# A change to a kernel

A Trainium2 kernel in raw Bass. Each change is traced through the code before it is run; then its result is given, and at the end why.

## The inputs

From the reference program:

~~~python
kernel_name = 'mk_gps_d1_gnn_r8_794c06'
~~~

The reference program's inputs, by name, type and shape:

~~~text
x: float32 [6250, 256]
src: int32 [100000]
dst: int32 [100000]
edge_attr_16: float32 [100000, 16]
edge_attr_4: float32 [100000, 4]
L0_gnn_W_n: float32 [256, 256]
L0_gnn_attn_l: float32 [8, 32, 4]
L0_gnn_attn_r: float32 [8, 32, 4]
L0_gnn_attn_m: float32 [8, 16, 4]
L0_mix_w_qkv: float32 [1536, 256]
L0_mix_w_out: float32 [256, 512]
L0_mix_b_out: float32 [256]
L0_ffn_router_w: float32 [8, 256]
L0_ffn_w1: float32 [8, 682, 256]
L0_ffn_w2: float32 [8, 256, 682]
L0_ffn_w3: float32 [8, 682, 256]
~~~

## The kernel

This version passes the check below. Parts that the changes do not touch are left out, as marked.

~~~python
from contextlib import ExitStack
import numpy as np
import concourse.bass as bass
from concourse import mybir
P = 128
F32 = mybir.dt.float32
I32 = mybir.dt.int32
ALU = mybir.AluOpType
ACT = mybir.ActivationFunctionType
AX = mybir.AxisListType
ds = bass.ds
NODES, DIM = 6250, 256
EDGES, EPRO, TYPES = 100000, 16, 4
GHEADS, GDIM = 8, 32
MHEADS, MDIM = 8, 64
INNER = MHEADS * MDIM
EXPERTS, HID = 8, 682
# ... lines 18 to 20 left out
NT = 2 * -(-NODES // (2 * P))
NP = NT * P
KC = DIM // P
ET = 7
GROUP = ET * P
NG = 4 * -(-EDGES // (4 * GROUP))
EP = NG * GROUP
NBUF = 4
HT = GHEADS * TYPES
ROW = DIM + HT
AGG = DIM + GHEADS
# ... lines 32 to 37 stand in the diff
    table = nc.dram_tensor("node_table", [NP, ROW], F32).ap()
    er_table = nc.dram_tensor("right_scores", [NP, HT], F32).ap()
    pens_d = nc.dram_tensor("chain_penalties", [NG + 2, 4 * P], F32).ap()
    agg_d = nc.dram_tensor("aggregate", [NP, AGG], F32).ap()
    with ExitStack() as ctx:
        ident = ctx.enter_context(nc.sbuf_tensor("ident", [P, P], F32))
        iota_row = ctx.enter_context(nc.sbuf_tensor("iota_row", [P, P], F32))
        iota_col = ctx.enter_context(nc.sbuf_tensor("iota_col", [P, 1], F32))
        zeros = ctx.enter_context(nc.sbuf_tensor("zeros", [P, 512], F32))
        eps_col = ctx.enter_context(nc.sbuf_tensor("eps_col", [P, 1], F32))
        mix = ctx.enter_context(nc.sbuf_tensor("mix_matrix", [P, KC, DIM], F32))
        constants(nc, ident, iota_row, iota_col, zeros, eps_col)
        project_nodes(nc, x, w_n, w_nT, attn_lr, ident, eps_col, zeros, xnT_d, table, er_table, agg_d)
# ... lines 51 to 57 stand in the diff
        with eng.Fori(1, count) as i:
            body(i)
    return run
def tools(nc, ctx, tag):
    def sb(name, shape, dt=F32):
        return ctx.enter_context(nc.sbuf_tensor(f"{tag}_{name}", shape, dt))
    def ps(name):
        return ctx.enter_context(nc.psum_tensor(f"{tag}_{name}", [P, 512], F32))
    taken = []
    ctx.callback(lambda: (nc.clear_and_free_semaphores(taken), nc.all_engine_barrier()))
    def sem(name):
        taken.append(nc.alloc_semaphore(f"{tag}_{name}"))
        return taken[-1]
    passed = sem("passed")
    def hold(eng):
        eng.sem_inc(passed, 1)
    def sems(name, n=2):
        return [sem(f"{name}{j}") for j in range(n)]
    return sb, ps, sem, sems, hold
def constants(nc, ident, iota_row, iota_col, zeros, eps_col):
    with ExitStack() as ctx:
        sb, ps, sem, sems, hold = tools(nc, ctx, "const")
        row_i, col_i = sb("row_i", [P, P], I32), sb("col_i", [P, 1], I32)
        blank, counted = sem("blank"), sem("counted")
        block = ctx.enter_context(nc.Block())
        @block.gpsimd
        def _(pool):
            pool.memset(zeros[:, :], 0.0)
            pool.memset(eps_col[:, :], EPS)
            pool.memset(ident[:, :], 0.0).then_inc(blank, 1)
            pool.iota(row_i[:, :], [[1, P]], base=0, channel_multiplier=0).then_inc(counted, 1)
            pool.iota(col_i[:, :], [[1, 1]], base=0, channel_multiplier=1).then_inc(counted, 1)
            pool.wait_ge(blank, 1)
            pool.affine_select(out=ident[:, :], in_=ident[:, :], compare_op=ALU.not_equal, fill=1.0,
                               base=0, pattern=[[-1, P]], channel_multiplier=1)
        @block.vector
        def _(dve):
            dve.wait_ge(counted, 2)
            dve.tensor_copy(iota_row[:, :], row_i[:, :])
            dve.tensor_copy(iota_col[:, :], col_i[:, :])
def project_nodes(nc, x, w_n, w_nT, attn_lr, ident, eps_col, zeros, xnT_d, table, er_table, agg_d):
    WID = DIM + 2 * HT
    with ExitStack() as ctx:
        sb, ps, sem, sems, hold = tools(nc, ctx, "proj")
        wn_T, lr = sb("wnT", [P, KC, DIM]), sb("lr", [P, KC, 2 * HT])
        wcat = sb("wcat", [P, KC, WID])
        xt, xn = sb("x", [P, 2, DIM]), sb("xn", [P, 2, DIM])
        stats, mv = sb("stats", [P, 2, 6]), sb("mv", [P, 2, 2])
        sd, rs = sb("sd", [P, 2]), sb("rs", [P, 2])
        xT, proj = sb("xT", [P, 2, KC, P]), sb("proj", [P, 2, WID])
        pT, pP = [ps("T0"), ps("T1")], [ps("P0"), ps("P1")]
        weights_in, scores_folded, wcat_ready = sem("weights_in"), sem("scores_folded"), sem("wcat_ready")
        x_in, stats_ok, mv_ok, sd_ok, rs_ok, xn_ok, turned, xT_ok, projected, proj_ok, stored = (
            sems(n) for n in ("x_in", "stats", "mv", "sd", "rs", "xn", "turned", "xT", "projected", "proj_ok", "stored"))
        cleared = sem("cleared")
        block = ctx.enter_context(nc.Block())
        @block.sync
        def _(sp):
# ... lines 116 to 118 left out
            for t in range(NT):
                sp.dma_start(agg_d[t * P:(t + 1) * P, :], zeros[:, 0:AGG]).then_inc(cleared, 16)
            @turns(sp, NT // 2)
            def _(i):
                for b in range(2):
                    t = 2 * i + b
                    sp.wait_ge(xn_ok[b], i)
                    hold(sp)
                    sp.dma_start(xt[:, b, :], x[ds(t * P, P), :]).then_inc(x_in[b], 16)
            sp.wait_ge(cleared, 16 * NT)
        @block.gpsimd
        def _(pool):
            @turns(pool, NT // 2)
            def _(i):
                for b in range(2):
                    t = 2 * i + b
                    pool.wait_ge(xT_ok[b], i + 1)
                    pool.dma_start(xnT_d[ds(t, 1), :, :].rearrange("o p n -> (o p) n"),
                                   xT[:, b, :, :].rearrange("p k n -> p (k n)")).then_inc(stored[b], 16)
                    pool.wait_ge(proj_ok[b], i + 1)
                    pool.dma_start(table[ds(t * P, P), :], proj[:, b, 0:ROW]).then_inc(stored[b], 16)
                    pool.dma_start(er_table[ds(t * P, P), :], proj[:, b, ROW:WID]).then_inc(stored[b], 16)
            for b in range(2):
                pool.wait_ge(stored[b], 48 * (NT // 2))
# ... lines 143 to 166 left out
        def _(act):
            @turns(act, NT // 2)
            def _(i):
                for b in range(2):
                    t = 2 * i + b
                    act.wait_ge(mv_ok[b], i + 1)
                    act.activation(sd[:, b:b + 1], mv[:, b, 1:2], ACT.Sqrt, bias=eps_col[:, 0:1]).then_inc(sd_ok[b], 1)
                    act.wait_ge(turned[b], i + 1)
                    act.wait_ge(stored[b], 48 * i)
                    act.activation(xT[:, b, :, :].rearrange("p k n -> p (k n)"), pT[b][:, 0:KC * P],
                                   ACT.Copy).then_inc(xT_ok[b], 1)
        @block.tensor
        def _(pe):
            pe.wait_ge(weights_in, 48)
            for m in range(KC):
                for k in range(KC):
                    last = pe.matmul(pP[0][:, m * 2 * HT:(m + 1) * 2 * HT], wn_T[:, k, m * P:(m + 1) * P],
# ... lines 184 to 187 left out
            def _(i):
                for b in range(2):
# ... lines 190 to 192 left out
                    for k in range(KC):
                        last = pe.transpose(pT[b][:, k * P:(k + 1) * P], xn[:, b, k * P:(k + 1) * P], ident[:, :])
# ... lines 195 to 206 left out
        sb, ps, sem, sems, hold = tools(nc, ctx, "mix")
        wkv, wmean = sb("wkv", [P, KC, KV]), sb("wmean", [P, KC * GROUPS])
        wq, wo = sb("wq", [P, PAIRS, DIM]), sb("wo", [P, PAIRS, DIM])
        xT = sb("xT", [P, 2, KC * P])
# ... lines 211 to 221 left out
        block = ctx.enter_context(nc.Block())
        @block.sync
        def _(sp):
            sp.dma_start(wkv[:, :, :], w_kvT.rearrange("(k p) n -> p k n", p=P)).then_inc(weights_in, 16)
            sp.dma_start(wq[:, :, :], w_q.rearrange("(k p) n -> p k n", p=P)).then_inc(weights_in, 16)
            sp.dma_start(wo[:, :, :], w_oT.rearrange("(k p) n -> p k n", p=P)).then_inc(weights_in, 16)
            @turns(sp, NT // 2)
            def _(i):
                for b in range(2):
                    t = 2 * i + b
                    sp.wait_ge(kv_ok[b], i)
                    hold(sp)
                    sp.dma_start(xT[:, b, :], xnT_d[ds(t, 1), :, :].rearrange("o p n -> (o p) n")).then_inc(xT_in[b], 16)
# ... lines 235 to 278 left out
            def _(i):
                for b in range(2):
                    t = 2 * i + b
                    act.wait_ge(kv_ok[b], i + 1)
                    act.wait_ge(var_ok[b], i)
                    for h in range(2):
                        act.activation(sq[:, b, h * INNER:(h + 1) * INNER], pkv[b][h][:, :], ACT.Square).then_inc(sq_ok[b], 1)
                    act.wait_ge(dots_ok[b], i)
                    act.activation(vc[:, b, :], pkv[b][1][:, :], ACT.Copy).then_inc(vc_ok[b], 1)
                    act.wait_ge(var_ok[b], i + 1)
                    act.activation(sd[:, b, :], var[:, b, :], ACT.Sqrt, bias=eps_col[:, 0:1],
                                   scale=1.0 / MDIM).then_inc(sd_ok[b], 1)
# ... lines 291 to 329 left out
def edges(nc, src, dst, dst_first, dst_last, dst_head, dst_tail, dst_before, dst_after, dst_cols, mask, epro, attn_m,
          ident, iota_row, iota_col, zeros, table, er_table, pens_d, agg_d):
    GA = NG + 2
    H, TT = GHEADS, TYPES
    with ExitStack() as ctx:
        sb, ps, sem, sems, hold = tools(nc, ctx, "edge")
# ... lines 336 to 345 left out
        dstb, oht, oh = sb("dstb", [P, 2, GROUP], I32), sb("oht", [P, 2, GROUP]), sb("oh", [P, 2, ET, P])
# ... lines 347 to 357 left out
        pB = ps("B")
# ... lines 359 to 361 left out
        group_in, oht_ok, oh_ok, r_done, z_ok, zm_ok, s_ok, e_ok, f_ok, b_ok, m_ok, tails_up = (
            sems(n) for n in ("group_in", "oht", "oh", "r_done", "z", "zm", "s", "e", "f", "b", "m", "tails_up"))
        seed_ok, rscan_ok, lscan_ok, c_ok, d_ok, cd_up, uc_ok, ud_ok, m2_ok, m3_ok, q_ok, fd_ok, fac_ok, cs_ok = (
            sems(n) for n in ("seed", "rscan", "lscan", "c", "d", "cd_up", "uc", "ud", "m2", "m3", "q", "fd", "fac", "cs"))
        penx_ok, osum_ok, stored, carry_up = (sems(n) for n in ("penx", "osum", "stored", "carry_up"))
# ... lines 367 to 369 left out
        block = ctx.enter_context(nc.Block())
# ... lines 371 to 400 left out
            def _(i):
                for b in range(4):
                    g, c, u = 4 * i + b, b % 2, 2 * i + b // 2
                    w = sp.value_load(dst_first[0:1, ds(g, 1)], min_val=0, max_val=NP - P)
                    sp.wait_ge(osum_ok[c], u + 1)
                    hold(sp)
                    sp.wait_ge(stored[1 - c], 16 * (2 * i + (b + 1) // 2))
                    hold(sp)
                    sp.dma_start(agg_d[ds(w, P), :], osum[:, c, :]).then_inc(stored[c], 16)
                    load(g + 2, c, u + 1)
# ... lines 411 to 417 left out
            def _(i):
                for b in range(4):
                    g = 4 * i + b
                    pool.wait_ge(out_done[b], i)
                    pool.tensor_copy(idx[:, b, :], src_all[:, ds(g, 1), :].rearrange("p o t -> p (o t)")).then_inc(idx_ok[b], 1)
                    pool.wait_ge(idx_ok[b], i + 1)
                    hold(pool)
                    for t in range(ET):
                        pool.indirect_dma_start(G[:, b, t, :], None, table, bass.IndirectOffsetOnAxis(idx[:, b, t:t + 1], 0)
                                                ).then_inc(gathered[b], 16)
        @block.vector
        def _(dve):
            dve.wait_ge(indices_in, 64)
            n = 0
            def then(ins):
                nonlocal n
                n += 1
                ins.then_inc(pre, 1)
                dve.wait_ge(pre, n)
# ... lines 437 to 472 left out
            def _(i):
                for b in range(4):
# ... lines 475 to 531 left out
                    dve.tensor_tensor(cs[:, c, 0:DIM].rearrange("p (h d) -> p h d", h=H), pC[0:1, 0:DIM].rearrange("p (h d) -> p h d", h=H),
                                      fac[:, c, :].rearrange("p (h o) -> p h o", o=1).to_broadcast([1, H, GDIM]), ALU.mult).then_inc(cs_ok[c], 1)
                    dve.tensor_tensor(cs[:, c, DIM:AGG], pC[0:1, DIM:AGG], fac[:, c, :], ALU.mult).then_inc(cs_ok[c], 1)
                    dve.wait_ge(p_ok[b], i + 1)
                    g4 = G[:, b, :, 0:DIM].rearrange("p t (h d) -> p t h d", h=H)
                    dve.tensor_tensor(g4, g4, G[:, b, :, DIM:AGG].rearrange("p t (h o) -> p t h o", o=1)
                                      .to_broadcast([P, ET, H, GDIM]), ALU.mult).then_inc(msg_ok[b], 1)
        @block.scalar
        def _(act):
            act.wait_ge(ready, 1)
            @turns(act, NG // 4)
            def _(i):
                for b in range(4):
                    g, c, u = 4 * i + b, b % 2, 2 * i + b // 2
                    act.wait_ge(b_ok[c], u)
                    for k, a in enumerate((pen_prev, pen_next)):
                        act.activation(penx[:, c, k, :].rearrange("p (h t) -> p h t", h=H), a[:, ds(g, 1), :].to_broadcast([P, H, ET]),
                                       ACT.Copy).then_inc(penx_ok[c], 1)
# ... lines 550 to 558 left out
                    act.wait_ge(stored[c], 16 * u)
                    act.wait_ge(carry_up[c], u + c)
                    act.activation(osum[:, c, :], pO[c][:, 0:AGG], ACT.Copy).then_inc(osum_ok[c], 1)
        @block.tensor
        def _(pe):
            pe.wait_ge(ready, 1)
            pe.wait_ge(small_in, 32)
            def scores(c, u):
# ... lines 567 to 569 left out
                for t in range(ET):
                    o = pR[c][:, t * HT:(t + 1) * HT]
                    pe.matmul(o, ep[:, c, t * P:(t + 1) * P], am[:, :], start=True, stop=False)
                    last = pe.matmul(o, oht[:, c, t * P:(t + 1) * P], erw[:, c, :], start=False, stop=True)
                last.then_inc(r_done[c], 1)
            pe.matmul(pC[0:1, 0:AGG], zeros[:, 0:1], zeros[:, 0:AGG], start=True, stop=True).then_inc(carry_up[1], 1)
            scores(0, 0)
            @turns(pe, NG // 4)
            def _(i):
                for b in range(4):
                    g, c, u = 4 * i + b, b % 2, 2 * i + b // 2
                    ends = [a[:, c, :].rearrange("p (h t) -> p h t", h=H) for a in (f1, b1)]
# ... lines 582 to 586 left out
                    pe.transpose(pA[c][0:H, P:2 * P], ends[1][:, :, 0], ident[:, :]).then_inc(tails_up[c], 1)
# ... lines 588 to 593 left out
                    pe.transpose(pB[:, c * 2 * H + H:c * 2 * H + 2 * H], dd[:, c, :], ident[0:H, 0:H]).then_inc(cd_up[c], 1)
                    scores(1 - c, 2 * i + (b + 1) // 2)
                    pe.wait_ge(msg_ok[b], i + 1)
                    pe.wait_ge(oh_ok[c], u + 1)
                    pe.wait_ge(osum_ok[c], u)
                    for t in range(ET):
                        pe.matmul(pO[c][:, 0:AGG], oh[:, c, t, :], G[:, b, t, 0:AGG], start=(t == 0), stop=False)
                    pe.wait_ge(cs_ok[c], 2 * u + 2)
# ... lines 602 to 616 stand in the diff
        xt, ag, xT = sb("x", [P, 2, DIM]), sb("agg", [P, 2, AGG]), sb("xT", [P, 2, KC * P])
        bias, rw, iota8 = sb("bias", [P, DIM]), sb("rw", [P, KC, E]), sb("iota8", [P, E])
        iota8_i = sb("iota8_i", [P, E], I32)
        den, rden, gr, x2 = sb("den", [P, 2, GHEADS]), sb("rden", [P, 2, GHEADS]), sb("gr", [P, 2, DIM]), sb("x2", [P, 2, DIM])
        xa, xb = sb("xa", [P, 2, DIM]), sb("xb", [P, 2, DIM])
        stats, mv, sd, rs = sb("stats", [P, 2, 6]), sb("mv", [P, 2, 2]), sb("sd", [P, 2]), sb("rs", [P, 2])
        xn, xT2 = sb("xn", [P, 2, DIM]), sb("xT2", [P, 2, KC * P])
        lg, top, nm, pr, sm, rsm = sb("lg", [P, 2, E]), sb("top", [P, 2, E]), sb("nm", [P, 2]), sb("pr", [P, 2, E]), sb("sm", [P, 2]), sb("rsm", [P, 2])
        topi, topf = sb("topi", [P, 2, E], mybir.dt.uint32), sb("topf", [P, 2, E])
        oh = sb("oh", [P, 2, 2, E])
        prn, tp, dn, rdn, gt = sb("prn", [P, 2, E]), sb("tp", [P, 2, E]), sb("dn", [P, 2]), sb("rdn", [P, 2]), sb("gt", [P, 2, E])
        pm, pT, pl = [ps("m0"), ps("m1")], [ps("T0"), ps("T1")], [ps("l0"), ps("l1")]
        const_in, counted, iota_ok = sem("const_in"), sem("counted"), sem("iota_ok")
# ... lines 630 to 636 stand in the diff
            sp.dma_start(bias[:, :], b_out.to_broadcast([P, DIM])).then_inc(const_in, 16)
            sp.dma_start(rw[:, :, :], router.rearrange("(k p) e -> p k e", p=P)).then_inc(const_in, 16)
            @turns(sp, NT // 2)
            def _(i):
                for b in range(2):
                    t = 2 * i + b
                    sp.wait_ge(x2_ok[b], i)
                    hold(sp)
                    sp.dma_start(xt[:, b, :], x[ds(t * P, P), :]).then_inc(tile_in[b], 16)
                    sp.dma_start(ag[:, b, :], agg_d[ds(t * P, P), :]).then_inc(tile_in[b], 16)
                    sp.dma_start(xT[:, b, :], xnT_d[ds(t, 1), :, :].rearrange("o p n -> (o p) n")).then_inc(tile_in[b], 16)
# ... lines 648 to 668 stand in the diff
                for b in range(2):
                    t = 2 * i + b
                    n = 0
                    def then(ins):
                        nonlocal n
                        n += 1
                        ins.then_inc(own[b], 1)
                        dve.wait_ge(own[b], OWN * i + n)
                    col = lambda a: a[:, b:b + 1]
                    dve.wait_ge(tile_in[b], 48 * i + 48)
                    then(dve.tensor_scalar(den[:, b, :], ag[:, b, DIM:AGG], 1e-30, None, ALU.max))
                    then(dve.reciprocal(rden[:, b, :], den[:, b, :]))
                    then(dve.tensor_tensor(gr[:, b, :].rearrange("p (h d) -> p h d", h=GHEADS), ag[:, b, 0:DIM].rearrange("p (h d) -> p h d", h=GHEADS),
                                           rden[:, b, :].rearrange("p (h o) -> p h o", o=1).to_broadcast([P, GHEADS, GDIM]), ALU.mult))
# ... lines 683 to 689 stand in the diff
                    hold(dve)
                    dve.bn_aggr(mv[:, b, :], stats[:, b, :]).then_inc(mv_ok[b], 1)
# ... lines 692 to 697 stand in the diff
                    dve.wait_ge(lg_ok[b], i + 1)
                    hold(dve)
                    then(dve.max(top[:, b, :], lg[:, b, :]))
                    hold(dve)
                    then(dve.max_index(topi[:, b, :], top[:, b, :], lg[:, b, :]))
                    then(dve.tensor_copy(topf[:, b, :], topi[:, b, :]))
                    dve.tensor_scalar(col(nm), top[:, b, 0:1], -1.0, None, ALU.mult).then_inc(nm_ok[b], 1)
                    dve.wait_ge(pr_ok[b], i + 1)
                    then(dve.tensor_reduce(col(sm), pr[:, b, :], AX.X, ALU.add))
                    then(dve.reciprocal(col(rsm), col(sm)))
                    then(dve.tensor_scalar(prn[:, b, :], pr[:, b, :], col(rsm), None, ALU.mult))
# ... lines 709 to 720 stand in the diff
            def _(i):
                for b in range(2):
# ... lines 723 to 735 stand in the diff
                    pe.wait_ge(tile_in[b], 48 * i + 48)
                    pe.wait_ge(x2_ok[b], i)
                    for k in range(KC):
                        last = pe.matmul(pm[b][:, 0:DIM], xT[:, b, k * P:(k + 1) * P], mix[:, k, :], start=(k == 0), stop=(k == KC - 1))
                    last.then_inc(mixed[b], 1)
                    pe.wait_ge(xn_ok[b], i + 1)
                    pe.wait_ge(xT2_ok[b], i)
                    for k in range(KC):
                        last = pe.transpose(pT[b][:, k * P:(k + 1) * P], xn[:, b, k * P:(k + 1) * P], ident[:, :])
                    last.then_inc(turned[b], 1)
                    pe.wait_ge(xT2_ok[b], i + 1)
                    pe.wait_ge(lg_ok[b], i)
# ... lines 748 to 851 stand in the diff
    a = {k: np.asarray(v) for k, v in inputs.items()}
    def rows(v, n):
        return np.concatenate([v, np.zeros((n - v.shape[0],) + v.shape[1:], v.dtype)])
    src = rows(a["src"], EP)
    dst = np.concatenate([a["dst"], np.full(EP - EDGES, NODES, a["dst"].dtype)])
    grouped = dst.reshape(NG, P, ET)
    head, tail = grouped[:, :, 0].reshape(-1), grouped[:, :, -1].reshape(-1)
    before = np.concatenate([np.full(1, -1, dst.dtype), tail[:-1]])
    after = np.concatenate([head[1:], np.full(1, -1, dst.dtype)])
    chain = [rows(v.reshape(NG, P), NG + 2) for v in (head, tail, before, after)]
    first, last = rows(grouped[:, 0, 0], NG + 2)[None], rows(grouped[:, -1, -1], NG + 2)[None]
# ... lines 863 to 876 left out
    w2T = np.zeros((EXPERTS, HP, DIM), np.float32)
    w2T[:, :HID] = a["L0_ffn_w2"].transpose(0, 2, 1)
    arrays = dict(
        x=rows(a["x"], NP), src=src.reshape(NG, P, ET).transpose(1, 0, 2), dst=grouped.transpose(1, 0, 2),
        dst_first=first, dst_last=last, dst_head=chain[0], dst_tail=chain[1], dst_before=chain[2], dst_after=chain[3],
        dst_cols=columns, mask=mask, epro=epro, w_n=a["L0_gnn_W_n"], w_nT=a["L0_gnn_W_n"].T,
        attn_lr=lr.reshape(DIM, 2 * HT), attn_m=attn_m, w_kvT=w_qkv[INNER:].T, w_q=w_qkv[:INNER],
        w_oT=a["L0_mix_w_out"].T, b_out=a["L0_mix_b_out"][None], router=a["L0_ffn_router_w"].T,
        w1T=hidden_columns(a["L0_ffn_w1"]), w3T=hidden_columns(a["L0_ffn_w3"]), w2T=w2T)
# ... lines 886 to 892 stand in the diff
~~~

## The check

Each version is built for the chip and then run in the instruction-level simulator with its race detector on. The run must end, and the outputs must be finite and agree with the reference within bounds. A version can fail by a data race, a semaphore race, a deadlock, NaN or inf, wrong values, a read of memory that it has not written, or a refusal by the build. The simulator fills memory that was never written with NaN and refuses most reads of bytes that still belong to an earlier tile.

## Change 1, to the kernel above

~~~diff
--- before.py
+++ after.py
@@ -32,6 +32,11 @@
 HC = 6
 HW = -(-HID // HC)
 HP = HC * HW
+SENT = DIM + 2
+BLK = 2 * P
+CAP = NP + BLK
+NBLK = 2 * -(-((2 * NODES + EXPERTS * (BLK - 1)) // BLK) // 2)
+TRASH = float(1 << 20)
 def build(nc, x, src, dst, dst_first, dst_last, dst_head, dst_tail, dst_before, dst_after, dst_cols, mask, epro,
           w_n, w_nT, attn_lr, attn_m, w_kvT, w_q, w_oT, b_out, router, w1T, w3T, w2T, out):
     xnT_d = nc.dram_tensor("xn_transposed", [NT, P, KC * P], F32).ap()
@@ -51,7 +56,7 @@
         mix_matrix(nc, xnT_d, w_kvT, w_q, w_oT, zeros, eps_col, mix)
         edges(nc, src, dst, dst_first, dst_last, dst_head, dst_tail, dst_before, dst_after, dst_cols, mask, epro,
               attn_m, ident, iota_row, iota_col, zeros, table, er_table, pens_d, agg_d)
-        feed_forward(nc, x, xnT_d, agg_d, mix, b_out, router, w1T, w3T, w2T, ident, eps_col, out)
+        feed_forward(nc, x, xnT_d, agg_d, mix, b_out, router, w1T, w3T, w2T, ident, eps_col, zeros, out)
 def turns(eng, count):
     def run(body):
         body(0)
@@ -602,15 +607,17 @@
                     pe.matmul(pO[c][:, 0:AGG], e0[:, :], cs[:, c, :], start=False, stop=True).then_inc(out_done[b], 1)
                     pe.wait_ge(osum_ok[c], u + 1)
                     pe.matmul(pC[0:1, 0:AGG], lastc[:, c:c + 1], osum[:, c, :], start=True, stop=True).then_inc(carry_up[c], 1)
-def feed_forward(nc, x, xnT_d, agg_d, mix, b_out, router, w1T, w3T, w2T, ident, eps_col, out):
+def feed_forward(nc, x, xnT_d, agg_d, mix, b_out, router, w1T, w3T, w2T, ident, eps_col, zeros, out):
     E = EXPERTS
     x2_d = nc.dram_tensor("x_after_mixing", [NP, DIM], F32).ap()
-    xT2_d = nc.dram_tensor("xn2_transposed", [NT, P, KC * P], F32).ap()
+    sent_d = nc.dram_tensor("rows_by_expert", [E * CAP + BLK, SENT], F32).ap()
+    y_d = nc.dram_tensor("expert_outputs", [2 * NP, DIM], F32).ap()
     with ExitStack() as outer:
-        gates = outer.enter_context(nc.sbuf_tensor("gates", [P, NT, E], F32))
-        combine(nc, x, xnT_d, agg_d, mix, b_out, router, ident, eps_col, x2_d, xT2_d, gates)
-        experts(nc, x2_d, xT2_d, w1T, w3T, w2T, gates, out)
-def combine(nc, x, xnT_d, agg_d, mix, b_out, router, ident, eps_col, x2_d, xT2_d, gates):
+        counts = outer.enter_context(nc.sbuf_tensor("counts", [P, E], F32))
+        combine(nc, x, xnT_d, agg_d, mix, b_out, router, ident, eps_col, x2_d, sent_d, counts)
+        experts(nc, sent_d, counts, w1T, w3T, w2T, ident, zeros, y_d)
+        finish(nc, x2_d, y_d, out)
+def combine(nc, x, xnT_d, agg_d, mix, b_out, router, ident, eps_col, x2_d, sent_d, counts):
     E = EXPERTS
     with ExitStack() as ctx:
         sb, ps, sem, sems, hold = tools(nc, ctx, "comb")
@@ -630,7 +637,14 @@
         tile_in, mixed, turned, xT2_ok, routed, stored, sd_ok, x2_ok, xn_ok, mv_ok, pr_ok, nm_ok, lg_ok = (
             sems(n) for n in ("tile_in", "mixed", "turned", "xT2", "routed", "stored", "sd", "x2", "xn", "mv", "pr", "nm", "lg"))
         own = sems("own")
-        OWN = 21
+        OWN = 25
+        valid, code, lim, trash = sb("valid", [P, NT]), sb("code", [P, NT, 2], I32), sb("lim", [P, NT]), sb("trash", [P, NT])
+        node_i, ind, pos = sb("node_i", [P, NT], I32), sb("ind", [P, 2, E]), sb("pos", [P, 2, E])
+        nxt, upper, ones = sb("nxt", [P, 2, E]), sb("upper", [P, P]), sb("ones", [P, P])
+        pick, slot, slot_i = sb("pick", [P, 2, 2, E]), sb("slot", [P, 2, 2]), sb("slot_i", [P, 2, 2], I32)
+        oh2, rows = sb("oh2", [P, 2, 2, E]), sb("rows", [P, 2, 2, SENT])
+        ind_ok, ranked, pos_ok, slot_ok, sent, rows_ok = (sems(n) for n in ("ind", "ranked", "pos", "slot", "sent", "rows"))
+        tri, consts = sem("tri"), sem("consts")
         block = ctx.enter_context(nc.Block())
         @block.sync
         def _(sp):
@@ -648,21 +662,39 @@
         @block.gpsimd
         def _(pool):
             pool.iota(iota8_i[:, :], [[1, E]], base=0, channel_multiplier=0).then_inc(counted, 1)
+            pool.iota(node_i[:, :], [[P, NT]], base=0, channel_multiplier=1).then_inc(counted, 1)
+            pool.iota(code[:, :, :], [[2 * P, NT], [1, 2]], base=0, channel_multiplier=2).then_inc(counted, 1)
+            pool.memset(ones[:, :], 1.0).then_inc(counted, 1)
+            pool.memset(upper[:, :], 1.0).then_inc(tri, 1)
+            pool.wait_ge(tri, 1)
+            pool.affine_select(out=upper[:, :], in_=upper[:, :], compare_op=ALU.is_gt, fill=0.0,
+                               base=0, pattern=[[1, P]], channel_multiplier=-1).then_inc(counted, 1)
             @turns(pool, NT // 2)
             def _(i):
                 for b in range(2):
                     t = 2 * i + b
                     pool.wait_ge(x2_ok[b], i + 1)
                     pool.dma_start(x2_d[ds(t * P, P), :], x2[:, b, :]).then_inc(stored[b], 16)
-                    pool.wait_ge(xT2_ok[b], i + 1)
-                    pool.dma_start(xT2_d[ds(t, 1), :, :].rearrange("o p n -> (o p) n"), xT2[:, b, :]).then_inc(stored[b], 16)
+                    pool.wait_ge(slot_ok[b], i + 1)
+                    pool.wait_ge(rows_ok[b], 3 * i + 3)
+                    hold(pool)
+                    for k in range(2):
+                        pool.indirect_dma_start(sent_d, bass.IndirectOffsetOnAxis(slot_i[:, b, k:k + 1], 0), rows[:, b, k, :], None,
+                                                bounds_check=E * CAP - 1, oob_is_err=False).then_inc(sent[b], 16)
             for b in range(2):
-                pool.wait_ge(stored[b], 32 * (NT // 2))
+                pool.wait_ge(stored[b], 16 * (NT // 2))
+                pool.wait_ge(sent[b], 32 * (NT // 2))
         @block.vector
         def _(dve):
-            dve.wait_ge(counted, 1)
+            dve.wait_ge(counted, 5)
             dve.tensor_copy(iota8[:, :], iota8_i[:, :]).then_inc(iota_ok, 1)
-            dve.wait_ge(iota_ok, 1)
+            dve.tensor_copy(lim[:, :], node_i[:, :]).then_inc(iota_ok, 1)
+            dve.wait_ge(iota_ok, 2)
+            dve.tensor_scalar(valid[:, :], lim[:, :], float(NODES), None, ALU.is_lt).then_inc(iota_ok, 1)
+            dve.tensor_scalar(nxt[:, 0, :], iota8[:, :], float(CAP), None, ALU.mult).then_inc(iota_ok, 1)
+            dve.wait_ge(iota_ok, 4)
+            dve.tensor_scalar(trash[:, :], valid[:, :], -TRASH, TRASH, ALU.mult, ALU.add).then_inc(iota_ok, 1)
+            dve.wait_ge(iota_ok, 5)
             dve.wait_ge(const_in, 32)
             @turns(dve, NT // 2)
             def _(i):
@@ -683,7 +715,7 @@
                     then(dve.tensor_tensor(xa[:, b, :], gr[:, b, :], xt[:, b, :], ALU.add))
                     dve.wait_ge(mixed[b], i + 1)
                     then(dve.tensor_tensor(xb[:, b, :], pm[b][:, 0:DIM], bias[:, :], ALU.add))
-                    dve.wait_ge(stored[b], 32 * i)
+                    dve.wait_ge(stored[b], 16 * i)
                     dve.tensor_tensor(x2[:, b, :], xa[:, b, :], xb[:, b, :], ALU.add).then_inc(x2_ok[b], 1)
                     dve.wait_ge(x2_ok[b], i + 1)
                     then(dve.bn_stats(stats[:, b, :], x2[:, b, :]))
@@ -692,6 +724,7 @@
                     dve.wait_ge(sd_ok[b], i + 1)
                     then(dve.reciprocal(col(rs), col(sd)))
                     dve.wait_ge(turned[b], i)
+                    dve.wait_ge(rows_ok[b], 3 * i)
                     dve.tensor_scalar(xn[:, b, :], x2[:, b, :], mv[:, b, 0:1], col(rs), ALU.subtract, ALU.mult).then_inc(xn_ok[b], 1)
                     dve.wait_ge(routed[b], i + 1)
                     dve.tensor_copy(lg[:, b, :], pl[b][:, 0:E]).then_inc(lg_ok[b], 1)
@@ -709,12 +742,26 @@
                     for k in range(2):
                         then(dve.tensor_scalar(oh[:, b, k, :], iota8[:, :], topf[:, b, k:k + 1], None, ALU.is_equal))
                     then(dve.tensor_tensor(tp[:, b, :], oh[:, b, 0, :], oh[:, b, 1, :], ALU.add))
+                    dve.tensor_scalar(ind[:, b, :], tp[:, b, :], valid[:, ds(t, 1)], None, ALU.mult).then_inc(ind_ok[b], 1)
                     then(dve.tensor_tensor(gt[:, b, :], tp[:, b, :], prn[:, b, :], ALU.mult))
                     then(dve.tensor_reduce(col(dn), gt[:, b, :], AX.X, ALU.add))
                     then(dve.tensor_scalar(col(rdn), col(dn), 1e-9, None, ALU.add))
                     then(dve.reciprocal(col(dn), col(rdn)))
-                    then(dve.tensor_scalar(gates[:, ds(t, 1), :].rearrange("p o e -> p (o e)"), gt[:, b, :], col(dn), None, ALU.mult))
+                    then(dve.tensor_scalar(tp[:, b, :], gt[:, b, :], col(dn), None, ALU.mult))
+                    both = lambda a: a[:, b, :].rearrange("p (o e) -> p o e", o=1).to_broadcast([P, 2, E])
+                    then(dve.tensor_tensor(oh2[:, b, :, :], oh[:, b, :, :], both(tp), ALU.mult))
+                    dve.wait_ge(sent[b], 32 * i)
+                    dve.tensor_reduce(rows[:, b, :, DIM + 1], oh2[:, b, :, :], AX.X, ALU.add).then_inc(rows_ok[b], 1)
+                    dve.tensor_copy(rows[:, b, :, DIM:DIM + 1].bitcast(I32), code[:, ds(t, 1), :].rearrange("p o (k n) -> p (o k) n", n=1)).then_inc(rows_ok[b], 1)
+                    dve.wait_ge(ranked[b], i + 1)
+                    then(dve.tensor_tensor(pos[:, b, :], nxt[:, b, :], pl[b][:, E:2 * E], ALU.add))
+                    dve.tensor_tensor(nxt[:, 1 - b, :], nxt[:, b, :], pl[b][:, 2 * E:3 * E], ALU.add).then_inc(pos_ok[b], 1)
+                    then(dve.tensor_tensor(pick[:, b, :, :], oh[:, b, :, :], both(pos), ALU.mult))
+                    then(dve.tensor_reduce(slot[:, b, :], pick[:, b, :, :], AX.X, ALU.add))
+                    dve.tensor_scalar(slot_i[:, b, :], slot[:, b, :], trash[:, ds(t, 1)], None, ALU.add).then_inc(slot_ok[b], 1)
+                    dve.wait_ge(pos_ok[b], i + 1)
                     assert n == OWN, n
+            dve.tensor_copy(counts[:, :], nxt[:, 0, :]).then_inc(consts, 1)
         @block.scalar
         def _(act):
             @turns(act, NT // 2)
@@ -723,13 +770,17 @@
                     act.wait_ge(mv_ok[b], i + 1)
                     act.activation(sd[:, b:b + 1], mv[:, b, 1:2], ACT.Sqrt, bias=eps_col[:, 0:1]).then_inc(sd_ok[b], 1)
                     act.wait_ge(turned[b], i + 1)
-                    act.wait_ge(stored[b], 32 * i)
+                    act.wait_ge(stored[b], 16 * i)
                     act.activation(xT2[:, b, :], pT[b][:, 0:KC * P], ACT.Copy).then_inc(xT2_ok[b], 1)
+                    act.wait_ge(sent[b], 32 * i)
+                    act.activation(rows[:, b, :, 0:DIM], xn[:, b, :].rearrange("p (o n) -> p o n", o=1).to_broadcast([P, 2, DIM]),
+                                   ACT.Copy).then_inc(rows_ok[b], 1)
                     act.wait_ge(nm_ok[b], i + 1)
                     act.activation(pr[:, b, :], lg[:, b, :], ACT.Exp, bias=nm[:, b:b + 1]).then_inc(pr_ok[b], 1)
         @block.tensor
         def _(pe):
             pe.wait_ge(const_in, 32)
+            pe.wait_ge(counted, 5)
             @turns(pe, NT // 2)
             def _(i):
                 for b in range(2):
@@ -748,104 +799,217 @@
                     for k in range(KC):
                         last = pe.matmul(pl[b][:, 0:E], xT2[:, b, k * P:(k + 1) * P], rw[:, k, :], start=(k == 0), stop=(k == KC - 1))
                     last.then_inc(routed[b], 1)
-def experts(nc, x2_d, xT2_d, w1T, w3T, w2T, gates, out):
-    E, B = EXPERTS, 3 * P
+                    pe.wait_ge(ind_ok[b], i + 1)
+                    pe.wait_ge(pos_ok[b], i)
+                    pe.matmul(pl[b][:, E:2 * E], upper[:, :], ind[:, b, :], start=True, stop=True)
+                    pe.matmul(pl[b][:, 2 * E:3 * E], ones[:, :], ind[:, b, :], start=True, stop=True).then_inc(ranked[b], 1)
+def experts(nc, sent_d, counts, w1T, w3T, w2T, ident, zeros, y_d):
+    E, TB = EXPERTS, BLK // P
     with ExitStack() as ctx:
         sb, ps, sem, sems, hold = tools(nc, ctx, "ffn")
-        w1, w3, w2 = sb("w1", [P, E, KC, HP]), sb("w3", [P, E, KC, HP]), sb("w2", [HW, E, HC, DIM])
-        xT, acc = sb("xT", [P, 2, KC * P]), sb("acc", [P, 2, DIM])
-        s1, h = sb("s1", [HW, 2, B]), sb("h", [HW, 2, 2, B])
-        ph1, ph3, py = [ps("h1a"), ps("h1b")], [ps("h3a"), ps("h3b")], [ps("y0"), ps("y1")]
-        w_in = sem("w_in")
-        tile_in, stored, acc_ok, own = (sems(n) for n in ("tile_in", "stored", "acc", "own"))
-        h_up, s_ok, h_ok, y_up, y_used = (sems(n) for n in ("h_up", "s", "h", "y_up", "y_used"))
+        w1, w3, w2 = sb("w1", [P, 2, KC, HP]), sb("w3", [P, 2, KC, HP]), sb("w2", [HW, 2, HC, DIM])
+        xr, xT, y = sb("xr", [P, 2, TB, SENT]), sb("xT", [P, 2, KC, BLK]), sb("y", [P, 2, TB, DIM])
+        s1, h = sb("s1", [HW, 2, 2, BLK]), sb("h", [HW, 3, 2, BLK])
+        J = NP // BLK
+        filler = sb("filler", [P, TB, SENT])
+        cap_i, cap_f, cnt, step_i, step_f = sb("cap_i", [1, E], I32), sb("cap_f", [1, E]), sb("cnt", [1, E]), sb("step_i", [1, J], I32), sb("step_f", [1, J])
+        more, nblk, ends = sb("more", [1, E, J]), sb("nblk", [1, E]), sb("ends", [1, E])
+        blk_i, blk_f = sb("blk_i", [1, NBLK], I32), sb("blk_f", [1, NBLK])
+        past, which, took, start = sb("past", [1, NBLK, E]), sb("which", [1, NBLK]), sb("took", [1, NBLK, E]), sb("start", [1, NBLK])
+        row_f, row0, ex_f = sb("row_f", [1, NBLK]), sb("row0", [1, NBLK]), sb("ex_f", [1, NBLK])
+        tab, fill_i, fill_f = sb("tab", [1, 2, NBLK], I32), sb("fill_i", [1, E], I32), sb("fill_f", [1, E])
+        ph1, ph3, py, pT = [ps("h1a"), ps("h1b")], [ps("h3a"), ps("h3b")], [ps("ya"), ps("yb")], [ps("Ta"), ps("Tb")]
+        counted, own, table_ok, filled = sem("counted"), sem("own"), sem("table_ok"), sem("filled")
+        w_in, x_in, turned, xT_ok, y_up, y_ok, stored = (sems(n) for n in ("w_in", "x_in", "turned", "xT", "y_up", "y", "stored"))
+        h_up, s_ok = sems("h_up"), sems("s")
+        h_ok = sems("h", 3)
+        y_used = sem("y_used")
         block = ctx.enter_context(nc.Block())
+        @block.gpsimd
+        def _(pool):
+            pool.iota(cap_i[:, :], [[CAP, E]], base=0, channel_multiplier=0).then_inc(counted, 1)
+            pool.iota(step_i[:, :], [[BLK, J]], base=0, channel_multiplier=0).then_inc(counted, 1)
+            pool.iota(blk_i[:, :], [[1, NBLK]], base=0, channel_multiplier=0).then_inc(counted, 1)
+            pool.iota(filler[:, :, DIM:DIM + 1].bitcast(I32), [[0, TB], [0, 1]], base=2 * NP, channel_multiplier=0).then_inc(counted, 1)
+            @turns(pool, NBLK // 2)
+            def _(i):
+                for b in range(2):
+                    pool.wait_ge(y_ok[b], TB * i + TB)
+                    hold(pool)
+                    for tt in range(TB):
+                        pool.indirect_dma_start(y_d, bass.IndirectOffsetOnAxis(xr[:, b, tt, DIM:DIM + 1].bitcast(I32), 0),
+                                                y[:, b, tt, :], None, bounds_check=2 * NODES - 1, oob_is_err=False).then_inc(stored[b], 16)
+            for b in range(2):
+                pool.wait_ge(stored[b], 16 * TB * (NBLK // 2))
+        @block.vector
+        def _(dve):
+            n = 0
+            def then(ins, sem=own):
+                nonlocal n
+                n += 1
+                ins.then_inc(own, 1)
+                dve.wait_ge(own, n)
+            dve.wait_ge(counted, 4)
+            then(dve.memset(filler[:, :, 0:DIM], 0.0))
+            then(dve.memset(filler[:, :, DIM + 1:SENT], 0.0))
+            then(dve.tensor_copy(cap_f[:, :], cap_i[:, :]))
+            then(dve.tensor_copy(step_f[:, :], step_i[:, :]))
+            then(dve.tensor_copy(blk_f[:, :], blk_i[:, :]))
+            then(dve.tensor_copy(fill_i[:, :], counts[0:1, :]))
+            then(dve.tensor_tensor(cnt[:, :], counts[0:1, :], cap_f[:, :], ALU.subtract))
+            then(dve.tensor_tensor(more[:, :, :], cnt[:, :].rearrange("p (e o) -> p e o", o=1).to_broadcast([1, E, J]),
+                                   step_f[:, :].rearrange("p (o j) -> p o j", o=1).to_broadcast([1, E, J]), ALU.is_gt))
+            then(dve.tensor_reduce(nblk[:, :], more[:, :, :], AX.X, ALU.add))
+            then(dve.tensor_copy(ends[:, :], nblk[:, :]))
+            for e in range(1, E):
+                then(dve.tensor_tensor(ends[:, e:e + 1], ends[:, e:e + 1], ends[:, e - 1:e], ALU.add))
+            then(dve.tensor_tensor(past[:, :, :], blk_f[:, :].rearrange("p (s o) -> p s o", o=1).to_broadcast([1, NBLK, E]),
+                                   ends[:, :].rearrange("p (o e) -> p o e", o=1).to_broadcast([1, NBLK, E]), ALU.is_ge))
+            then(dve.tensor_reduce(which[:, :], past[:, :, :], AX.X, ALU.add))
+            then(dve.tensor_tensor(took[:, :, :], past[:, :, :], nblk[:, :].rearrange("p (o e) -> p o e", o=1).to_broadcast([1, NBLK, E]), ALU.mult))
+            then(dve.tensor_reduce(start[:, :], took[:, :, :], AX.X, ALU.add))
+            then(dve.tensor_tensor(row0[:, :], blk_f[:, :], start[:, :], ALU.subtract))
+            then(dve.tensor_scalar(row0[:, :], row0[:, :], float(BLK), None, ALU.mult))
+            then(dve.scalar_tensor_tensor(row_f[:, :], which[:, :], float(CAP), row0[:, :], ALU.mult, ALU.add))
+            then(dve.tensor_scalar(tab[:, 0, :], row_f[:, :], float(E * CAP), None, ALU.min))
+            then(dve.tensor_scalar(tab[:, 1, :], which[:, :], float(E - 1), None, ALU.min))
+            dve.sem_inc(table_ok, 1)
+            @turns(dve, NBLK // 2)
+            def _(i):
+                for b in range(2):
+                    s = 2 * i + b
+                    for g in range(3):
+                        q = (3 * b + g) % 2
+                        nq = 3 * i + (3 * b + g) // 2
+                        dve.wait_ge(s_ok[q], nq + 1)
+                        dve.wait_ge(y_up[1 - b], TB * i + TB * b)
+                        dve.tensor_tensor(h[:, g, :, :].rearrange("p c n -> p (c n)"), s1[:, q, :, :].rearrange("p c n -> p (c n)"),
+                                          ph3[q][0:HW, :], ALU.mult).then_inc(h_ok[g], 1)
+                    dve.wait_ge(stored[b], 16 * TB * i)
+                    dve.wait_ge(y_up[b], TB * i + TB)
+                    for tt in range(TB):
+                        dve.tensor_scalar(y[:, b, tt, :], py[tt][:, 0:DIM], xr[:, b, tt, DIM + 1:SENT], None, ALU.mult).then_inc(y_ok[b], 1)
         @block.sync
         def _(sp):
+            sp.wait_ge(table_ok, 1)
             for e in range(E):
-                sp.dma_start(w1[:, e, :, :], w1T[e].rearrange("(k p) n -> p k n", p=P)).then_inc(w_in, 16)
-                sp.dma_start(w3[:, e, :, :], w3T[e].rearrange("(k p) n -> p k n", p=P)).then_inc(w_in, 16)
-                sp.dma_start(w2[:, e, :, :], w2T[e].rearrange("(k p) n -> p k n", p=HW)).then_inc(w_in, 16)
-            @turns(sp, NT // 2)
-            def _(i):
-                for b in range(2):
-                    t = 2 * i + b
-                    sp.wait_ge(stored[b], 16 * i)
+                r0 = sp.value_load(fill_i[0:1, e:e + 1], min_val=0, max_val=E * CAP - BLK)
+                sp.dma_start(sent_d[ds(r0, BLK), :].rearrange("(t p) n -> p t n", p=P), filler[:, :, :]).then_inc(filled, 16)
+            sp.dma_start(sent_d[E * CAP:E * CAP + BLK, :].rearrange("(t p) n -> p t n", p=P), filler[:, :, :]).then_inc(filled, 16)
+            sp.wait_ge(filled, 16 * (E + 1))
+            @turns(sp, NBLK // 2)
+            def _(i):
+                for b in range(2):
+                    s = 2 * i + b
+                    r0 = sp.value_load(tab[0:1, 0, ds(s, 1)], min_val=0, max_val=E * CAP)
+                    ex = sp.value_load(tab[0:1, 1, ds(s, 1)], min_val=0, max_val=E - 1)
+                    sp.wait_ge(stored[b], 16 * TB * i)
                     hold(sp)
-                    sp.dma_start(xT[:, b, :], xT2_d[ds(t, 1), :, :].rearrange("o p n -> (o p) n")).then_inc(tile_in[b], 16)
-                    sp.dma_start(acc[:, b, :], x2_d[ds(t * P, P), :]).then_inc(tile_in[b], 16)
-        @block.gpsimd
-        def _(pool):
-            @turns(pool, NT // 2)
-            def _(i):
-                for b in range(2):
-                    t = 2 * i + b
-                    pool.wait_ge(acc_ok[b], E * (i + 1))
-                    pool.dma_start(out[ds(t * P, P), :], acc[:, b, :]).then_inc(stored[b], 16)
-            for b in range(2):
-                pool.wait_ge(stored[b], 16 * (NT // 2))
+                    sp.dma_start(xr[:, b, :, :], sent_d[ds(r0, BLK), :].rearrange("(t p) n -> p t n", p=P)).then_inc(x_in[b], 16)
+                    sp.wait_ge(y_up[b], TB * i)
+                    hold(sp)
+                    for w, wT in ((w1, w1T), (w3, w3T)):
+                        sp.dma_start(w[:, b, :, :], wT[ds(ex, 1), :, :].rearrange("o (k p) n -> p (o k) n", p=P)).then_inc(w_in[b], 16)
+                    sp.dma_start(w2[:, b, :, :], w2T[ds(ex, 1), :, :].rearrange("o (k p) n -> p (o k) n", p=HW)).then_inc(w_in[b], 16)
+        @block.scalar
+        def _(act):
+            def transposed(i, b):
+                act.wait_ge(turned[b], i + 1)
+                act.wait_ge(h_up[1 - b if False else b], 0)
+                act.activation(xT[:, b, :, :].rearrange("p k n -> p (k n)"), pT[b][:, :], ACT.Copy).then_inc(xT_ok[b], 1)
+            @turns(act, NBLK // 2)
+            def _(i):
+                for b in range(2):
+                    transposed(i, b)
+                    for g in range(3):
+                        q = (3 * b + g) % 2
+                        nq = 3 * i + (3 * b + g) // 2
+                        act.wait_ge(h_up[q], nq + 1)
+                        if g == 0:
+                            act.wait_ge(h_ok[1 - b if False else 0], 2 * i + b) if False else None
+                        act.activation(s1[:, q, :, :].rearrange("p c n -> p (c n)"), ph1[q][0:HW, :], ACT.Silu).then_inc(s_ok[q], 1)
         @block.tensor
         def _(pe):
-            pe.wait_ge(w_in, 48 * E)
-            @turns(pe, NT // 2)
-            def _(i):
-                for b in range(2):
-                    pe.wait_ge(tile_in[b], 32 * i + 32)
-                    for e in range(E):
-                        step = (2 * i + b) * E + e
-                        for f in range(2):
-                            pe.wait_ge(h_ok[f], step)
-                            for w, p in ((w1, ph1), (w3, ph3)):
-                                for m in range(3):
-                                    for k in range(KC):
-                                        c0 = (3 * f + m) * HW
-                                        last = pe.matmul(p[f][0:HW, m * P:(m + 1) * P], w[:, e, k, c0:c0 + HW], xT[:, b, k * P:(k + 1) * P],
-                                                         start=(k == 0), stop=(k == KC - 1))
-                            last.then_inc(h_up[f], 1)
-                        y = e % 2
-                        pe.wait_ge(y_used[y], (2 * i + b) * (E // 2) + e // 2)
-                        for f in range(2):
-                            pe.wait_ge(h_ok[f], step + 1)
-                            for m in range(3):
-                                last = pe.matmul(py[y][:, 0:DIM], h[:, y, f, m * P:(m + 1) * P], w2[:, e, 3 * f + m, :],
-                                                 start=(f == 0 and m == 0), stop=(f == 1 and m == 2))
-                        last.then_inc(y_up[y], 1)
+            def transposes(i, b):
+                pe.wait_ge(x_in[b], 16 * i + 16)
+                pe.wait_ge(xT_ok[b], i)
+                for k in range(KC):
+                    for tt in range(TB):
+                        last = pe.transpose(pT[b][:, k * BLK + tt * P:k * BLK + (tt + 1) * P], xr[:, b, tt, k * P:(k + 1) * P], ident[:, :])
+                last.then_inc(turned[b], 1)
+            def hidden(i, b, g):
+                q = (3 * b + g) % 2
+                if q == 0:
+                    pe.wait_ge(h_ok[(g + 1) % 3], 2 * i + b - (0 if g >= 2 else 0)) if False else None
+                for w, p in ((w1, ph1), (w3, ph3)):
+                    for m in range(2):
+                        for k in range(KC):
+                            c0 = (2 * g + m) * HW
+                            last = pe.matmul(p[q][0:HW, m * BLK:(m + 1) * BLK], w[:, b, k, c0:c0 + HW], xT[:, b, k, :],
+                                             start=(k == 0), stop=(k == KC - 1))
+                last.then_inc(h_up[q], 1)
+            def outputs(s, b, g):
+                pe.wait_ge(h_ok[g], s + 1)
+                for tt in range(TB):
+                    for m in range(2):
+                        last = pe.matmul(py[tt][:, 0:DIM], h[:, g, m, tt * P:(tt + 1) * P], w2[:, b, 2 * g + m, :],
+                                         start=(g == 0 and m == 0), stop=(g == 2 and m == 1))
+                    if g == 2:
+                        last.then_inc(y_up[b], 1)
+            transposes(0, 0)
+            @turns(pe, NBLK // 2)
+            def _(i):
+                for b in range(2):
+                    s = 2 * i + b
+                    pe.wait_ge(w_in[b], 48 * i + 48)
+                    pe.wait_ge(xT_ok[b], i + 1)
+                    pe.wait_ge(h_ok[1], s)
+                    hidden(i, b, 0)
+                    pe.wait_ge(h_ok[2], s)
+                    hidden(i, b, 1)
+                    pe.wait_ge(y_ok[1 - b], TB * (i + b))
+                    outputs(s, b, 0)
+                    hidden(i, b, 2)
+                    outputs(s, b, 1)
+                    if b == 0:
+                        transposes(i, 1)
+                    else:
+                        transposes(i + 1, 0)
+                    outputs(s, b, 2)
+def finish(nc, x2_d, y_d, out):
+    W = 4
+    whole = NODES // (W * P)
+    spans = [(r, min(P, NODES - r)) for r in range(whole * W * P, NODES, P)]
+    with ExitStack() as ctx:
+        sb, ps, sem, sems, hold = tools(nc, ctx, "fin")
+        xt, yt, ys = sb("x", [P, 2, W, DIM]), sb("y", [P, 2, W, 2, DIM]), sb("ys", [P, 2, W, DIM])
+        tile_in, sum_ok, done, stored = (sems(n) for n in ("tile_in", "sum", "done", "stored"))
+        block = ctx.enter_context(nc.Block())
+        steps = [(j * W * P, W, P) for j in range(whole)] + [(r, 1, n) for r, n in spans]
+        @block.sync
+        def _(sp):
+            for j, (r, w, n) in enumerate(steps):
+                b = j % 2
+                sp.wait_ge(stored[b], 16 * (j // 2))
+                sp.dma_start(xt[0:n, b, 0:w, :], x2_d[r:r + w * n, :].rearrange("(p w) d -> p w d", w=w)).then_inc(tile_in[b], 16)
+                sp.dma_start(yt[0:n, b, 0:w, :, :], y_d[2 * r:2 * (r + w * n), :].rearrange("(p w k) d -> p w k d", w=w, k=2)).then_inc(tile_in[b], 16)
+        @block.vector
+        def _(dve):
+            for j, (r, w, n) in enumerate(steps):
+                b = j % 2
+                dve.wait_ge(tile_in[b], 32 * (j // 2) + 32)
+                dve.wait_ge(stored[b], 16 * (j // 2))
+                dve.tensor_tensor(ys[0:n, b, 0:w, :], yt[0:n, b, 0:w, 0, :], yt[0:n, b, 0:w, 1, :], ALU.add).then_inc(sum_ok[b], 1)
+                dve.wait_ge(sum_ok[b], j // 2 + 1)
+                dve.tensor_tensor(ys[0:n, b, 0:w, :], ys[0:n, b, 0:w, :], xt[0:n, b, 0:w, :], ALU.add).then_inc(done[b], 1)
         @block.scalar
         def _(act):
-            @turns(act, NT // 2)
-            def _(i):
-                for b in range(2):
-                    for e in range(E):
-                        step = (2 * i + b) * E + e
-                        for f in range(2):
-                            act.wait_ge(h_up[f], step + 1)
-                            act.wait_ge(h_ok[f], step)
-                            act.activation(s1[:, f, :], ph1[f][0:HW, 0:B], ACT.Silu).then_inc(s_ok[f], 1)
-        @block.vector
-        def _(dve):
-            @turns(dve, NT // 2)
-            def _(i):
-                for b in range(2):
-                    t = 2 * i + b
-                    dve.wait_ge(tile_in[b], 32 * i + 32)
-                    def add_y(e):
-                        y = e % 2
-                        dve.wait_ge(y_up[y], (2 * i + b) * (E // 2) + e // 2 + 1)
-                        if e:
-                            dve.wait_ge(acc_ok[b], E * i + e)
-                        dve.scalar_tensor_tensor(acc[:, b, :], py[y][:, 0:DIM], gates[:, ds(t, 1), e:e + 1].rearrange("p o e -> p (o e)"), acc[:, b, :],
-                                                 ALU.mult, ALU.add).then_inc(acc_ok[b], 1)
-                        dve.wait_ge(acc_ok[b], E * i + e + 1)
-                        dve.sem_inc(y_used[y], 1)
-                    for e in range(E):
-                        step = (2 * i + b) * E + e
-                        for f in range(2):
-                            dve.wait_ge(s_ok[f], step + 1)
-                            dve.tensor_tensor(h[:, e % 2, f, :], s1[:, f, :], ph3[f][0:HW, 0:B], ALU.mult).then_inc(h_ok[f], 1)
-                        if e:
-                            add_y(e - 1)
-                    add_y(E - 1)
-_OUT = (NODES, DIM)
+            for j, (r, w, n) in enumerate(steps):
+                b = j % 2
+                act.wait_ge(done[b], j // 2 + 1)
+                act.dma_start(out[r:r + w * n, :].rearrange("(p w) d -> p w d", w=w), ys[0:n, b, 0:w, :]).then_inc(stored[b], 16)
+            for b in range(2):
+                act.wait_ge(stored[b], 16 * ((len(steps) + 1 - b) // 2))
 def kernel(**inputs):
     import concourse.bacc as bacc
     from concourse.bass_utils import run_bass_kernel_spmd
@@ -886,7 +1050,7 @@
     arrays = {f"in_{k}": np.ascontiguousarray(v) for k, v in arrays.items()}
     nc = bacc.Bacc("TRN2", target_bir_lowering=False, num_devices=1)
     aps = [nc.dram_tensor(k, v.shape, mybir.dt.from_np(v.dtype), kind="ExternalInput").ap() for k, v in arrays.items()]
-    out = nc.dram_tensor("out_x", [NP, DIM], F32, kind="ExternalOutput").ap()
+    out = nc.dram_tensor("out_x", [NODES, DIM], F32, kind="ExternalOutput").ap()
     build(nc, *aps, out)
     r = run_bass_kernel_spmd(nc, [arrays], core_ids=[0])
-    return r.results[0]["out_x"][:NODES]
+    return r.results[0]["out_x"]
~~~

### Trace

1. Hunks in order.
 - New constants SENT, BLK, CAP, NBLK, TRASH; `zeros` is passed to `feed_forward`.
 - `feed_forward`: DRAM `sent_d` and `y_d`; `counts` replaces `gates`; a third phase `finish`.
 - `combine`: OWN 21 to 25; new tiles `valid`, `code`, `rows`, `nxt` and others; new semaphores `ind_ok`, `ranked`, `pos_ok`, `slot_ok`, `sent`, `rows_ok`; `stored` drops from 32 to 16 a turn; the Pool engine scatters into `sent_d`; two rank matmuls go into `pl[b]`.
 - `experts`: rewritten over 56 blocks of 256 rows with double-buffered weights; 8 PSUM tiles; semaphores `x_in`, `w_in`, `turned`, `xT_ok`, `h_up`, `s_ok`, `h_ok`, `y_up`, `y_ok`, `stored`.
 - `finish`: a static loop adding `x2_d` and the two `y_d` rows into `out`, now [NODES, DIM].

2. Sizes. NT = 50, NP = 6400, CAP = 6656. (12500 + 2040) // 256 = 56, so NBLK = 56 and NBLK // 2 = 28. The sum of ceil(count/256) over eight experts is at most 56, so the blocks suffice. J = 25 covers a count of 6250. `ph1`, `ph3`, `py`, `pT` are 8 tiles of 2 KiB, all 8 banks, which fits because each phase frees its own.

3. OWN. The `gates` call is replaced by one `then` on `tp`; `oh2`, `pos`, `pick` and `slot` add four. 21 + 4 = 25, as the assert wants.

4. Could `rows[b]` be overwritten while a scatter reads it? Both writers wait `sent[b], 32 * i`, and two scatters give 32 a turn. The Pool engine waits `rows_ok[b], 3 * i + 3`: one increment from ScalarE, two from VectorE. ScalarE's read of `xn` is covered by `dve.wait_ge(rows_ok[b], 3 * i)` ahead of the next `xn` write. `slot_i` is rewritten after the same `sent` wait. Ordered.

5. Rank and `pl[b]`. `upper` keeps 1 where j - p > 0, so the first matmul counts earlier partitions, and `ones` gives totals. The PE waits `ind_ok[b]`, which VectorE raises after copying `pl[b][:, 0:E]` out. The next turn's router matmul shares the bank with VectorE's reads of E:3E. It needs `xT2_ok[b]`, which needs `xn_ok[b]`, and VectorE reaches that `xn` only after `dve.wait_ge(pos_ok[b], i + 1)` of the previous turn. A `start=True` clears bits of the whole 2 KiB bank, not its data, as the Trainium skill's PSUM page states, and every earlier group there is finished. No bank conflict.

6. Scatter targets. Slot = e*CAP + rank for valid nodes; others gain 2^20, above `E * CAP - 1` = 53247, and are dropped. `code` = 256t + 2p + k = 2*node + k. Its copy passes values below 2^24 exactly. Fill rows carry 12800, above 12499. At most e*CAP + 6250 + 256 rows are filled, below the next expert's base at 6656.

7. Expert table. `ends` is cumulative, `which` counts ends at or below the block number, and the row is `which*CAP + (blk - start)*256`. For unused blocks `which` is 8 and the min gives E*CAP, whose 256 rows the ninth fill wrote. SP waits `filled, 16 * (E + 1)` before loading. All reads are of written rows.

8. Hidden buffers: q = (3s + g) % 2. Does hidden number m wait for VectorE's read of number m - 2?
 - g = 0: `h_ok[1], s` covers (s-1, 1).
 - g = 1: `h_ok[2], s` covers (s-1, 2).
 - g = 2: `outputs(s, b, 0)` waited `h_ok[0], s + 1`.
 ScalarE's dead `if False` waits therefore remove nothing needed for `s1`: it waits `h_up[q]`, which follows those waits on the PE.

9. `h[g]` and `py`. VectorE waits `y_up[1 - b], TB * i + TB * b`: for s = 1, y_up[0] >= 2; for s = 2, y_up[1] >= 2. That is all outputs of s - 1. The PE waits `y_ok[1 - b], TB * (i + b)` before restarting `py`: for s = 1, y_ok[0] >= 2. Both are met by earlier work, with no cycle.

10. SP against the PE in early trips. SP loads `xr[b]` after `stored[b], 32 * i` and weights after `y_up[b], 2 * i`. At s = 0 the PE calls `transposes(0, 1)`, needing x_in[1] >= 16, which SP issues unconditionally in turn 0. At s = 1 it calls `transposes(1, 0)`, needing x_in[0] >= 32. SP's turn 1 load waits stored[0] >= 32, the stores of block 0, whose outputs finished earlier. Middle trip i = 13, b = 1: `transposes(14, 0)` needs x_in[0] >= 240, the fifteenth load, which exists.

11. Does the look-ahead stop at the end? The PE runs `@turns(pe, NBLK // 2)`, so i = 0 to 27. At i = 27, b = 1 the code takes

 `else: transposes(i + 1, 0)`

 unconditionally, that is `transposes(28, 0)`, whose first line is `pe.wait_ge(x_in[b], 16 * i + 16)` = x_in[0] >= 464.

 The only increment of `x_in` is `.then_inc(x_in[b], 16)` inside `@turns(sp, NBLK // 2)`. It runs 28 times for b = 0: 28 * 16 = 448. No load stands before or after that loop. The passing `edges` loop also looks ahead, but its SP body loads `g + 2`, so extra loads feed that wait; here SP loads only block s.

12. Could anything else lift it to 464? The semaphore belongs to this phase and no other line names `x_in`. The wait on `xT_ok[0] >= 28` is met, so `x_in` alone blocks. The PE then never issues `outputs(55, 1, 2)`; y_up[1] stays at 54, VectorE waits for 56, and the Pool engine's final `stored[1]` wait of 16*2*28 = 896 stays at 864. The block cannot end.

13. `finish`: 12 steps of 512 rows and one of 106, so 13. Final waits are 16*7 and 16*6, matching 7 even and 6 odd steps. It is consistent but unreachable.

14. Weighing. The address and buffer traffic in `combine` and `experts` is ordered by the lines quoted. A lesser risk is how the race detector treats two unordered scatters into disjoint rows of `sent_d`. The 464-against-448 wait is certain on every schedule and does not depend on data. The forecast is that the run hangs at the last block of `experts`.

Verdict before the run: it deadlocks (chance of passing: 3 in 100).

### Result

The version deadlocked.

~~~text
DeadlockException: Deadlock detected!
simulate(): machine quiescent with 7 timeline(s) still parked — deadlock:
  The program has branches, so an instruction said to be still to come may never run.
  Core 0: PE is stuck at I-4189 (EventSemaphore, just before kernel.py:938): ffn_x_in0 (Sem107) is 448 and must be >= 464. Everything found on this core that adds to it has run; SP I-3851 (DMACopy, kernel.py:908) is the last in program order.
  Core 0: ACT is stuck at I-4207 (EventSemaphore): barrier_Pool_Activation_PE_DVE_SP_release (Sem97) is 0 and must be >= 1. PL I-4216 (EventSemaphore, just before kernel.py:72) would add 4, but comes 11 instructions after I-3483, where PL is stuck; 3 more instructions would add to it.
  Core 0: DVE is stuck at I-3619 (TensorScalarPtr, kernel.py:891): ffn_y_up1 (Sem114) is 54 and must be >= 56. PE I-4196 (Matmult, kernel.py:955) adds 1 on each pass of its loop, and PE is stuck in that loop at I-4189; 1 more instruction would add to it.
  Core 0: SP is stuck at I-4213 (EventSemaphore): barrier_Pool_Activation_PE_DVE_SP_release (Sem97) is 0 and must be >= 1. PL I-4216 (EventSemaphore, just before kernel.py:72) would add 4, but comes 11 instructions after I-3483, where PL is stuck; 3 more instructions would add to it.
  Core 0: PL is stuck at I-3483 (EventSemaphore, just before kernel.py:840): ffn_y1 (Sem116) is 54 and must be >= 56. DVE I-3619 (TensorScalarPtr, kernel.py:891) adds 1 on each pass of its loop, and DVE is stuck in that loop at I-3619; 1 more instruction would add to it.
~~~

## Trying a fix

Step 11 found it: PE is stuck on `ffn_x_in0`, 448 against 464, in `transposes(28, 0)`. SP must supply a twenty-ninth load of `xr[:, 0]` after its loop, behind `stored[0]` at 896; this keeps the look-ahead and takes rows already filled.

~~~diff
--- before.py
+++ after.py
@@ -912,4 +912,7 @@
                         sp.dma_start(w[:, b, :, :], wT[ds(ex, 1), :, :].rearrange("o (k p) n -> p (o k) n", p=P)).then_inc(w_in[b], 16)
                     sp.dma_start(w2[:, b, :, :], w2T[ds(ex, 1), :, :].rearrange("o (k p) n -> p (o k) n", p=HW)).then_inc(w_in[b], 16)
+            sp.wait_ge(stored[0], 16 * TB * (NBLK // 2))
+            hold(sp)
+            sp.dma_start(xr[:, 0, :, :], sent_d[E * CAP:E * CAP + BLK, :].rearrange("(t p) n -> p t n", p=P)).then_inc(x_in[0], 16)
         @block.scalar
         def _(act):
~~~

The extra load brings `x_in[0]` to 464. Its wait for 896 on `stored[0]` needs only block 54, whose outputs the PE issued before block 55, so there is no cycle, and the wait also protects `xr[:, 0]` from readers. The surplus transpose writes `pT[0]` after `xT_ok[0]` reaches 28, and nothing reads it. The remaining risk is `finish`, which has never run, and the comparison of values; its counts of seven and six steps agree. Chance of passing: 88 in 100.

The patched version passed the check.

The run confirms that the twenty-ninth load ends the hang, and that `finish` and the output values pass; the patched version was not run on a chip. The patch cures the fault and keeps the look-ahead. It adds one load, and it keeps four surplus transposes whose result nothing reads. Writing the last trip out without `transposes(i + 1, 0)` would be another mend. No run tested `hold(sp)` without the new `stored[0]` wait.

## Why change 1 failed

A wait must not ask for more than all the increments of its semaphore can give. The rule follows from what the code counts.

Before the change the expert loop did not look ahead. The PE waited `tile_in[b], 32 * i + 32` for the tile of its own trip, and SP's two loads for each `b` gave exactly that.

A chip would hang as well: the Trainium skill's page on debugging hangs lists unsatisfiable semaphore waits as a cause.

The trace in hindsight. Steps 11 and 12 decided it: the first with the count, the second with the chain to VectorE.

One detail of step 12 is false: "the Pool engine's final `stored[1]` wait of 16*2*28 = 896 stays at 864". The numbers 896 and 27 * 32 = 864 are right, but Pool never reaches that wait. It is parked inside its loop at `pool.wait_ge(y_ok[b], TB * i + TB)`, with `ffn_y1` at 54 and 56 needed. The same step's "no other line names `x_in`" holds only within `experts`: `project_nodes` has an `x_in` of its own, which is a different semaphore and adds nothing here.

Step 11's remark that in `edges` "extra loads feed that wait" rests partly on left-out lines: `load(g + 2, c, u + 1)` is printed, but neither the body of `load` nor the waits in `scores` are.

Step 14's doubt about unordered scatters into `sent_d` is settled for the checker: the patched version keeps them unchanged and passes.

To carry over. When a software-pipelined loop prefetches the next block unconditionally, work out the wait of the call made in its last trip and compare it with the total of all the producer's increments, inside its loop and outside. If the wait asks for more, either the last trip leaves the call out, or the producer posts the missing increment, with its load ordered after the last use of the buffer.
